# A change to a kernel

A Trainium2 kernel in raw Bass. Each change is traced through the code before it is run; then its result is given, and at the end why.

## The kernel

This version passes the check below. Parts that the changes do not touch are left out, as marked.

~~~python
from contextlib import ExitStack, contextmanager
import numpy as np
import concourse.bass as bass
from concourse import mybir
from concourse.alu_op_type import AluOpType as ALU
F32, BF16 = mybir.dt.float32, mybir.dt.bfloat16
I32, I16 = mybir.dt.int32, mybir.dt.int16
ACT = mybir.ActivationFunctionType
AX = mybir.AxisListType.X
P = 128
J = 4
CHUNK = P * J
WIN = 32
HEADS, HD = 4, 32
ROW = P + HEADS
SLOTS = 8
TILE = 125
BLK = 2 * TILE
BS = 5
PAIR = 2
GROUP = 4
SPAN = PAIR * GROUP
PER_BLOCK = P // SPAN
PER_SUPER = P // GROUP
BATCH = 16
PER_BATCH = BATCH // GROUP
PLACES = 3
# ... lines 28 to 30 left out
MASK = 2.0**64
def gnn_program(nc, x, src, dst, edge_attr, edge_weight, W0s, W1s, bns, W_node, W_edge, a, out):
    N, E = x.shape[0], src.shape[0]
    LAYERS, FE = W0s.shape[0], edge_attr.shape[1]
    CH = -(-E // CHUNK)
    GRP = -(-CH // P)
    FULL, TAIL = (CH - 1) // P, (CH - 1) % P
    LAST = E - (CH - 1) * CHUNK
    NP = N + WIN
    NBLK, NT = N // BLK, N // TILE
    BITERS = NBLK // BS
    NWIN = -(-N // WIN)
    HI = -(-N // P)
    NLAST = N - (HI - 1) * P
    HE = HI + HI % 2
    NPAIR = N // PAIR
    NSUPER = -(-NPAIR // P)
# ... lines 48 to 64 stand in the diff
            return ctx.enter_context(nc.sbuf_tensor(name, shape, dt))
        def sem(name):
            return ctx.enter_context(nc.semaphore(name))
        def dram(name, shape, dt=F32):
            return nc.dram_tensor(name, shape, dt).ap()
        adjacency = dram("adjacency", (HI, P, HI * P))
        h_rows = dram("h_rows", (N, P))
        att_rows = dram("att_rows", (N, ROW))
        x1_rows = dram("x1_rows", (N, P))
        deg_row = dram("deg_row", (1, N))
        base_rows = dram("base_rows", (2 * GRP, P))
        idx_all = sb("idx_all", [P, CH, J], I32)
        dst_rel = sb("dst_rel", [P, CH, J])
        mid = sb("mid", [P, NP])
        PLACE = HI * P
        ARENA = max((PLACES + 1) * PLACE, 8 * GRP * CHUNK, 3 * NP + SLOTS * J * ROW)
        arena = sb("arena", [P, ARENA])
        scratch = sb("scratch", [P, 2 * CHUNK + 18 * P + 20 * P])
# ... lines 83 to 87 left out
        HOT = (P + 7 * HE) * BATCH // 2
        work = sb("work", [P, max(6200, 2 * HOT + CHUNK + 3 * P // 2)])
        w0 = sb("w0", [P, LAYERS, P])
# ... lines 91 to 94 left out
        ident = sb("ident", [P, P])
# ... lines 96 to 98 left out
        iota_win = iota_blk[:, 0:WIN]
# ... lines 100 to 106 left out
        pair_node = sb("pair_node", [P, NSUPER])
# ... lines 108 to 112 left out
        pair_start = sb("pair_start", [P, NSUPER], I32)
        cut_at = sb("cut_at", [P, 3])
        below = sb("below", [P, NSUPER, 3])
        pair_deg = sb("pair_deg", [P, NSUPER, PAIR])
        bank = [ctx.enter_context(nc.psum_tensor(f"bank{i}", [P, 512], F32)) for i in range(8)]
        def cut(start, *shape, dt=F32, of=None):
            n = int(np.prod(shape))
            v = (work if of is None else of)[:, start:start + n]
            if dt != F32:
                v = v.bitcast(dt)
            if len(shape) == 2:
                v = v.rearrange("p (a b) -> p a b", b=shape[1])
            if len(shape) == 3:
                v = v.rearrange("p (a b c) -> p a b c", b=shape[1], c=shape[2])
            return v
        place = [cut(k * PLACE, HI, P, of=arena) for k in range(PLACES)]
        h_nodes = cut(ARENA - PLACE, HI, P, of=arena)
# ... lines 130 to 133 left out
        def nodes_of(b):
            return slice(b * P, min(b * P + P, N))
        def count_of(b):
            return min(P, N - b * P)
        def bcast(v, axis, n):
            v = v.unsqueeze(axis)
            return v.broadcast_to([*v.shape[:axis], n, *v.shape[axis + 1:]])
        def after(eng, s, n):
            if not isinstance(n, int) or n >= 1:
                eng.wait_ge(s, n)
# ... lines 144 to 163 left out
        hot = cut(0, 2, HOT).rearrange("p s n -> p (s n)").bitcast(BF16).rearrange("p (s n) -> p s n", s=2)
# ... lines 165 to 168 left out
        below_junk = cut(2 * HOT + CHUNK, 3 * P // 2).bitcast(BF16).rearrange("p (k n) -> p k n", k=3)
# ... lines 170 to 173 left out
        staged, below_set, x_in, split = sem("staged"), sem("below_set"), sem("x_in"), sem("split")
        STEPS, SPLITS = 6, 4
        dst_words = dst.rearrange("(e o) -> e o", o=1)
        src_words = src.rearrange("(e o) -> e o", o=1)
        weight_words = edge_weight.rearrange("(e o) -> e o", o=1)
        def gather_run(pool, s):
            pool.indirect_dma_start(
                out=run_int[:, s % 2, :], out_offset=None, in_=dst_words,
                in_offset=bass.IndirectOffsetOnAxis(ap=run_start[:, s:s + 1], axis=0)).then_inc(runs_in[s % 2], 16)
        def gather_pairs(pool, s):
            for kind, table, of in ((SRC, src_words, pair_ints), (DST, dst_words, pair_ints),
                                    (WGT, weight_words, pair_rows)):
                pool.indirect_dma_start(
                    out=of[:, s % 2, kind, :], out_offset=None, in_=table,
                    in_offset=bass.IndirectOffsetOnAxis(ap=pair_start[:, s:s + 1], axis=0)).then_inc(pairs_in[s % 2], 16)
        def count_chunks(act, s, max_row):
            after(act, chunks_counted, s - 1)
            nc.scalar.activation(junk[:, s % 2, 0:CH], max_row[:, 0:CH], ACT.Sign, bias=pair_edge[:, s:s + 1], scale=-1.0,
                                 accum_out=chunk_sum[:, s:s + 1]).then_inc(chunks_counted, 1)
        def count_run(act, s):
# ... lines 194 to 196 left out
            nc.scalar.activation(junk[:, s % 2, :], run_int[:, s % 2, :], ACT.Sign, bias=pair_edge[:, s:s + 1], scale=-1.0,
                                 accum_out=run_sum[:, s:s + 1]).then_inc(runs_counted, 1)
        def set_runs(dve, first, end, chain, n):
            here = slice(first, end)
# ... lines 201 to 207 left out
        def set_starts(dve, first, end, chain, n):
            here = slice(first, end)
# ... lines 210 to 277 left out
        step = cut(0, GRP, CHUNK, of=mid)
# ... lines 279 to 297 left out
        with nc.Block() as block:
# ... lines 299 to 347 left out
            def _(pool):
# ... lines 349 to 363 left out
                pool.affine_select(out=ident[:, :], in_=ident[:, :], compare_op=ALU.not_equal, fill=1.0,
                                   base=0, pattern=[[-1, P]], channel_multiplier=1).then_inc(s_const, 1)
                pool.affine_select(out=head_sel[:, :], in_=head_sel[:, :], compare_op=ALU.is_ge, fill=0.0,
                                   base=0, pattern=[[-HD, HEADS]], channel_multiplier=1).then_inc(s_const, 1)
                pool.wait_ge(s_const, 6)
                pool.affine_select(out=head_sel[:, :], in_=head_sel[:, :], compare_op=ALU.is_ge, fill=0.0,
                                   base=HD - 1, pattern=[[HD, HEADS]], channel_multiplier=-1).then_inc(s_const, 1)
# ... lines 371 to 471 left out
            def _(pe):
                pe.wait_ge(s_const, 10)
                pe.wait_ge(s_bases, 1)
                nc.tensor.transpose(bank[4][0:2 * GRP, 0:P], bs, ident[:, :]).then_inc(s_basetr, 1)
                pe.wait_ge(s_float, 1)
                k = 0
                for g in range(GRP):
                    for f in (src_f, dst_f):
                        for j in range(J):
# ... lines 481 to 483 left out
                            nc.tensor.transpose(bank[k % 4][:, 0:P], f[:, g, j::J], ident[:, :]).then_inc(s_tr, 1)
# ... lines 485 to 496 left out
        def phase():
            with ExitStack() as st:
                held = []
                def new(name, n=None):
                    got = [st.enter_context(nc.semaphore(name if n is None else f"{name}{k}")) for k in range(n or 1)]
                    held.extend(got)
                    return got if n else got[0]
# ... lines 504 to 524 left out
        LAND = 16 * J
        def gather_chunk(pool, chunk_idx, out_rows, landed, table, width):
            for j in range(J):
                pool.indirect_dma_start(
                    out=out_rows[:, j, 0:width], out_offset=None, in_=table,
                    in_offset=bass.IndirectOffsetOnAxis(ap=chunk_idx[:, j:j + 1], axis=0),
                ).then_inc(landed, 16)
        deg_tile = sb("deg_tile", [P, NT])
        deg_out, deg_landed = sem("deg_out"), sem("deg_landed")
        pool_go, gen_landed = sem("pool_go"), sem("gen_landed")
        rows_landed = [sem(f"rows_landed{u}") for u in range(SLOTS)]
        place_in = [sem(f"place_in{k}") for k in range(PLACES)]
# ... lines 537 to 539 left out
        gen_plain = gen_plain.rearrange("p j n -> p (j n)").bitcast(BF16).rearrange("p (j n) -> p j n", n=BLK)
        gen_weight = cut(0, CH, J, of=scratch)
        gen_dst = cut(scratch.shape[1] - CH * J // 2, CH * J // 2, of=scratch).bitcast(I16).rearrange("p (c j) -> p c j", j=J)
        gen_deg = cut(0, NP, of=arena)
        gen_rows = cut(NP, J, ROW, of=arena)
        sparse_rows = cut(0, RING, J, P)
        sparse_weight = cut(0, NCH, J, of=scratch)
        sparse_mark = cut(NCH * J, 2, J, WIN, of=scratch)
# ... lines 548 to 553 stand in the diff
        product_bank = bank[6:8]
        def load_base(c, least=0):
            return nc.values_load_multi_w_load_instructions(
                base_int[0:1, c:c + 1], engines=[mybir.EngineType.DVE], min_val=least, max_val=N - 1,
                skip_runtime_bounds_check_because="the chip clamps a chunk's first node to 0 and N - 1, and the wide flag "
                                                  "is set where the first of the sparse chunks lies too low")[1][0]
        def block_stats(b):
            nc.vector.bn_stats(stats[:, b, :], mid[:, nodes_of(b)])
        def load_place(sp, layer, b):
            sp.dma_start(place[b % PLACES].rearrange("p h d -> p (h d)"), adjacency[b]).then_inc(place_in[b % PLACES], 16)
# ... lines 564 to 575 left out
        def load_weights(sp):
            begin, full, part = (CH - 1) * CHUNK, LAST // J, LAST % J
            sp.dma_start(sparse_weight[:, 0:NCH - 1, :], edge_weight[FIRST_CH * CHUNK:begin].rearrange(
                "(c p j) -> p c j", p=P, j=J), allow_slow_non_contiguous=True).then_inc(weight_in, 16)
            if full:
                sp.dma_start(sparse_weight[0:full, NCH - 1, :], edge_weight[begin:begin + full * J].rearrange(
                    "(p j) -> p j", j=J), allow_slow_non_contiguous=True).then_inc(weight_in, 16)
            if part:
                sp.dma_start(sparse_weight[full:full + 1, NCH - 1, 0:part], edge_weight[begin + full * J:E].rearrange(
                    "(p j) -> p j", p=1), allow_slow_non_contiguous=True).then_inc(weight_in, 16)
        def aggregate(layer):
            first = layer == 0
            table = x if first else h_rows
            with phase() as new:
                high_ready, batch_ready = new("high_ready"), new("batch_ready")
                group_done, group_saved = new("group_done"), new("group_saved")
                place_out = new("place_out", PLACES)
                agg_done, agg_saved, product, saved = new("agg_done"), new("agg_saved"), new("product"), new("saved")
                deg_step, deg_done, weight_clear = new("deg_step"), new("deg_done"), new("weight_clear")
# ... lines 595 to 600 stand in the diff
                landed_before = LAND * layer * CH
                def first_product(pe, b):
                    pe.wait_ge(agg_saved, b + 1)
                    after(pe, saved, b - 1)
                    n = count_of(b)
                    nc.tensor.matmul(product_bank[b % 2][:, 0:n], w0[:, layer, :], mid[:, nodes_of(b)],
                                     start=True, stop=True).then_inc(product, 1)
                def save_aggregate(act, b):
                    act.wait_ge(agg_done, b + 1)
                    nc.scalar.copy(mid[:, nodes_of(b)], agg_bank[b % 2][:, 0:count_of(b)]).then_inc(agg_saved, 1)
                def add_self(dve, b):
                    dve.wait_ge(agg_done, b + 1)
                    here = mid[:, nodes_of(b)]
                    nc.vector.tensor_tensor(here, here, agg_bank[b % 2][:, 0:count_of(b)], ALU.add).then_inc(agg_saved, 1)
# ... lines 615 to 618 left out
                def mark_chunk(dve, c):
                    after(dve, summed, c - 1)
                    here = sparse_mark[:, c % 2]
                    nc.vector.tensor_tensor(here, bcast(iota_win, 1, J), bcast(dst_rel[:, FIRST_CH + c, :], 2, WIN),
                                            ALU.is_equal).then_inc(hot, 1)
                    dve.wait_ge(hot, c + 1)
                    nc.vector.tensor_tensor(here, here, bcast(sparse_weight[:, c, :], 2, WIN), ALU.mult).then_inc(marked, 1)
                def add_chunk(dve, c):
                    base = load_base(FIRST_CH + c, SUM_FROM)
                    dve.wait_ge(summed, c + 1)
                    after(dve, added, c)
                    here = sparse_sum[:, bass.ds(base - SUM_FROM, WIN)]
                    nc.vector.tensor_tensor(here, here, bank[c % 4][:, 0:WIN], ALU.add).then_inc(added, 1)
                def sum_chunk(pe, c):
                    k = c % RING
                    pe.wait_ge(sparse_in[k], LAND * ((layer - 1) * len(range(k, NCH, RING)) + c // RING + 1))
                    pe.wait_ge(marked, c + 1)
                    after(pe, added, c - 3)
                    for j in range(J):
# ... lines 638 to 643 stand in the diff
                    n = count_of(b)
                    nc.tensor.matmul(product_bank[b % 2][:, 0:n], w0[:, layer, :],
                                     sparse_sum[:, b * P - SUM_FROM:b * P - SUM_FROM + n], start=True, stop=True
                                     ).then_inc(product, 1)
                def save_product(act, b):
                    act.wait_ge(product, b + 1)
                    nc.scalar.copy(mid[:, nodes_of(b)], product_bank[b % 2][:, 0:count_of(b)]).then_inc(saved, 1)
                def stats_of(dve, b):
                    dve.wait_ge(saved, b + 1)
                    block_stats(b)
                def build_batch(dve, q):
# ... lines 655 to 659 left out
                    if q >= 2:
                        dve.wait_ge(group_done, PER_BATCH * (q - 1))
# ... lines 662 to 664 left out
                    nc.vector.tensor_tensor(by_two(high), bcast(high_iota[:, :].rearrange("p (n z) -> p n z", z=2), 1, BATCH),
                                            bcast(places[:, 1], 2, HE // 2), ALU.is_equal).then_inc(high_ready, 1)
# ... lines 667 to 669 left out
                    for k in range(3):
                        ins = nc.vector.tensor_tensor(
                            pair_hot[:, q % 2, k].rearrange("p w d (n z) -> p w d n z", z=2),
                            bcast(by_two(high), 2, PAIR),
                            bcast(staged_weights[:, s % 2, k, mine], 3, HE // 2), ALU.mult)
                    ins.then_inc(batch_ready, 1)
                with nc.Block() as block:
                    @block.sync
                    def _(sp):
# ... lines 679 to 689 stand in the diff
                                whole = (NSUPER - 1) * P * PAIR
                                sp.dma_start(deg_row[:, 0:whole].rearrange("o (s p k) -> p (o s) k", p=P, k=PAIR),
                                             pair_deg[:, 0:NSUPER - 1, :], allow_slow_non_contiguous=True
                                             ).then_inc(deg_out, 16)
                                sp.dma_start(deg_row[:, whole:].rearrange("o (p k) -> p (o k)", k=PAIR),
# ... lines 695 to 701 stand in the diff
                                    load_place(sp, layer, b)
                        with sp.Else():
                            if first:
                                sp.wait_ge(gen_added, CH * NBLK)
                                sp.sem_inc(deg_out, 16)
                                sp.dma_start(deg_row, gen_deg[0:1, 0:N]).then_inc(deg_out, 16)
                    @block.gpsimd
                    def _(pool):
                        wide = pool.value_load(wide_int[0:1, 0:1], min_val=0, max_val=1)
                        with pool.If(wide < 1):
                            if first:
                                pool.wait_ge(runs_set, 2)
                                for s in range(2, NSUPER):
# ... lines 715 to 723 stand in the diff
                                    after(pool, summed, c - RING + 1)
                                    gather_chunk(pool, idx_all[:, FIRST_CH + c, :], sparse_rows[:, c % RING],
                                                 sparse_in[c % RING], h_rows, P)
                        with pool.Else():
                            if not first:
                                pool.wait_ge(h_stored, 16 * H_STORES * layer)
                            with pool.Fori(0, CH) as c:
                                pool.wait_ge(gen_idx, c + 1)
                                pool.wait_ge(gen_free, c + 1)
                                pool.sem_inc(pool_go, 1)
                                gather_chunk(pool, idx[:, 0, :], gen_rows, gen_landed, table, P)
                    @block.vector
                    def _(dve):
# ... lines 737 to 749 stand in the diff
                                        dve.wait_ge(runs_counted, NSUPER)
                                        set_starts(dve, 2, NSUPER, deg_step, 1)
                                        nc.vector.memset(sparse_weight[:, :, :], 0.0).then_inc(weight_clear, 1)
# ... lines 753 to 765 stand in the diff
                                dve.wait_ge(weight_in, 16 * WEIGHT_LOADS)
                                dve.wait_ge(sum_set, 1)
                                mark_chunk(dve, 0)
                                mark_chunk(dve, 1)
                                for b in range(DENSE):
                                    for c in chunks_in(b):
                                        add_chunk(dve, c)
                                        if c + 2 < NCH:
# ... lines 774 to 779 left out
                        with dve.Else():
# ... lines 781 to 794 left out
                            with dve.Fori(0, CH) as c:
                                with dve.Fori(0, NBLK) as k:
                                    q = c * NBLK + k
                                    nc.vector.tensor_scalar(
                                        gen_rel, gen_dst[:, bass.ds(c, 1), :].rearrange("p c j -> p (c j)"),
                                        blk_start[:, bass.ds(k, 1)], None, ALU.subtract).then_inc(gen_rel_ready, 1)
# ... lines 801 to 814 left out
                                    dve.wait_ge(gen_added, q + 1)
                                dve.sem_inc(gen_free, 1)
                            for b in range(HI):
                                stats_of(dve, b)
                    @block.tensor
                    def _(pe):
                        wide = pe.value_load(wide_int[0:1, 0:1], min_val=0, max_val=1)
                        if first:
# ... lines 823 to 832 stand in the diff
                                            if g >= 3:
                                                pe.wait_ge(group_saved, g - 2)
                                            for j in range(min(GROUP, NPAIR - g * GROUP)):
                                                w = turn * GROUP + j
                                                for k3 in range(3):
                                                    ins = nc.tensor.matmul(
                                                        bank[g % 3][:, j * PAIR * HE:(j + 1) * PAIR * HE],
                                                        low_hot[:, q % 2, w, :],
# ... lines 841 to 858 stand in the diff
                                        k = b % PLACES
                                        pe.wait_ge(place_in[k], 16 * (loads_before(layer, k) + b // PLACES + 1))
                                        after(pe, agg_saved, b - 1)
                                        at = 0
                                        for c in chunks_in(b):
                                            end = spot(c) % HI + 1
                                            if end > at:
                                                ins = aggregate_block(b, place[k], at, end, HI - 1)
                                                at = end
                                            if at == HI:
                                                ins.then_inc(agg_done, 1)
                                                at = HI + 1
                                            sum_chunk(pe, c)
                                        if at < HI:
                                            aggregate_block(b, place[k], at, HI, HI - 1).then_inc(agg_done, 1)
# ... lines 874 to 877 left out
                        with pe.Else():
# ... lines 879 to 883 left out
                            if first:
                                for k in range(2 * GRP * J):
                                    g, j = divmod(k % (GRP * J), J)
                                    after(pe, gen_columns_kept, k - 3)
                                    nc.tensor.transpose(bank[k % 4][:, 0:P], (raw_w if k < GRP * J else dst_f)[:, g, j::J],
                                                        ident[:, :]).then_inc(gen_columns, 1)
                            with pe.Fori(0, CH) as c:
                                with pe.Fori(0, NBLK) as k:
                                    pe.wait_ge(gen_landed, c * LAND + (landed_before + LAND))
# ... lines 893 to 896 left out
                                    if first:
                                        for j in range(J):
                                            ins = nc.tensor.matmul(bank[1][:, 0:BLK], ones_b[:, :], gen_plain[:, j, :],
                                                                   start=(j == 0), stop=(j == J - 1))
                                    ins.then_inc(gen_summed, 1)
                            pe.wait_ge(gen_added, CH * NBLK)
                            pe.sem_inc(agg_saved, HI)
                            for b in range(HI):
                                first_product(pe, b)
                    @block.scalar
                    def _(act):
# ... lines 908 to 933 stand in the diff
                                                    below_junk[:, v, :], pair_rows[:, s % 2, REL, :], ACT.Sign,
# ... lines 935 to 944 stand in the diff
                                    save_product(act, b)
                        with act.Else():
                            for b in range(HI):
                                act.wait_ge(gen_turned, b + 1)
                                nc.scalar.copy(mid[:, nodes_of(b)], agg_bank[b % 2][:, 0:count_of(b)]).then_inc(gen_kept, 1)
                            if not first:
                                act.wait_ge(gen_landed, landed_before)
                            nc.scalar.copy(idx[:, 0, :], idx_all[:, 0, :]).then_inc(gen_idx, 1)
                            with act.Fori(1, CH) as c:
                                act.wait_ge(gen_landed, c * LAND + landed_before)
# ... lines 955 to 959 left out
        def fold_norm(dve, which, layer, n_stats, var_ready, std_ready, chain, folded):
# ... lines 961 to 967 left out
            nc.vector.tensor_scalar(small[:, 2:3], small[:, 1:2], BN_EPS, None, ALU.add).then_inc(var_ready, 1)
# ... lines 969 to 972 left out
            nc.vector.tensor_tensor(bn_shift[:, :], b, small[:, 5:6], ALU.subtract).then_inc(folded, 1)
# ... lines 974 to 980 left out
        def norm_wide(v, function):
            here = mid[:, wide_of(v)]
# ... lines 983 to 985 left out
        def second_product(layer):
            with phase() as new:
                var_ready, std_ready, chain, folded = new("var_ready"), new("std_ready"), new("chain"), new("folded")
                normed, product, saved_dve, saved_act = (new(n) for n in "normed product saved_dve saved_act".split())
                with nc.Block() as block:
# ... lines 991 to 1004 left out
                    def _(pe):
                        for v in range(NWIDE):
# ... lines 1007 to 1014 left out
                            nc.tensor.matmul(bank[v % 8][:, 0:width_of(v)], w1[:, layer, :], mid[:, wide_of(v)],
                                             start=True, stop=True).then_inc(product, 1)
                    @block.scalar
                    def _(act):
                        std(act, var_ready, std_ready)
                        act.wait_ge(folded, 1)
                        def save(v):
                            act.wait_ge(product, v + 1)
                            nc.scalar.copy(mid[:, wide_of(v)], bank[v % 8][:, 0:width_of(v)]).then_inc(saved_act, 1)
# ... lines 1024 to 1029 left out
                    def _(dve):
                        fold_norm(dve, 0, layer, HI, var_ready, std_ready, chain, folded)
                        kept = 0
                        for v in range(NWIDE):
                            if by_act(v):
                                dve.wait_ge(saved_act, v // 3 + 1)
                            else:
                                dve.wait_ge(product, v + 1)
                                nc.vector.tensor_copy(mid[:, wide_of(v)], bank[v % 8][:, 0:width_of(v)]).then_inc(saved_dve, 1)
# ... lines 1039 to 1117 left out
        def to_rows(xn):
            with phase() as new:
                var_ready, std_ready, chain, folded = new("var_ready"), new("std_ready"), new("chain"), new("folded")
                made, turned, added, res_landed = new("made"), new("turned"), new("added"), new("res_landed", BS)
                with nc.Block() as block:
# ... lines 1123 to 1126 left out
                    def _(act):
                        std(act, var_ready, std_ready)
                        act.wait_ge(folded, 1)
                        def f(b, s):
                            act.wait_ge(turned, b + 1)
                            nc.scalar.activation(slot_f[:, s, :], fblk(mid, b), ACT.Identity, bias=bn_shift[:, :],
                                                 scale=bn_scale[:, :]).then_inc(made, 1)
# ... lines 1134 to 1181 left out
        def layer_norm(xn):
            with phase() as new:
                chain, var_ready, std_ready = new("chain"), new("var_ready"), new("std_ready")
                normed, turned, kept, product, packed = (
# ... lines 1186 to 1291 left out
        def attention():
            with phase() as new:
# ... lines 1294 to 1330 left out
                with nc.Block() as block:
# ... lines 1332 to 1393 left out
                    def _(dve):
# ... lines 1395 to 1426 left out
                        def maximum(q, u):
# ... lines 1428 to 1430 left out
                            nc.vector.tensor_tensor_reduce(out=score[:, d, :], in0=score[:, d, :], in1=bank[d][:, :],
                                                           scale=1.0, scalar=0.0, op0=ALU.add, op1=ALU.max,
                                                           accum_out=top[:, d, 1:2]).then_inc(maxed, 1)
# ... lines 1434 to 1493 left out
                        def invert_row(b, half):
                            here = row_exp[:, b % 2, half * TILE:(half + 1) * TILE]
# ... lines 1496 to 1533 left out
                        def norm_row(b):
                            dve.wait_ge(row_step[b % 2], ROW_STEPS * (b // 2) + 9)
                            for t in range(2):
                                here = row_out[0:TILE, b % 2, t, :]
# ... lines 1538 to 1900 left out
        for layer in range(LAYERS):
# ... lines 1902 to 1926 left out
~~~

## The check

Each version is built for the chip and then run in the instruction-level simulator with its race detector on. The run must end, and the outputs must be finite and agree with the reference within bounds. A version can fail by a data race, a semaphore race, a deadlock, NaN or inf, wrong values, a read of memory that it has not written, or a refusal by the build. The simulator fills memory that was never written with NaN and refuses most reads of bytes that still belong to an earlier tile.

## Change 1, to the kernel above

~~~diff
--- before.py
+++ after.py
@@ -48,17 +48,22 @@
     NGROUP = -(-NPAIR // GROUP)
     NWIDE = -(-N // WIDE)
     NBATCH = -(-NPAIR // BATCH)
-    DENSE = HI - HI * 11 // 49
+    DENSE = (HI - HI * 11 // 49) // 2 * 2
     SPARSE_FROM = DENSE * P
     NCH = -(-E * (N - SPARSE_FROM) // (N * CHUNK)) + 4
     FIRST_CH = CH - NCH
+    BUILT = DENSE // 2
+    COUNTED = NSUPER - BUILT
+    FIRST_RING = 4 if DENSE >= 32 else 2
+    RING_FROM = DENSE - 1 - FIRST_RING * J
+    TAIL_FROM = RING_FROM - 2 * COUNTED
     SUM_FROM = SPARSE_FROM - BLK
     NSUM = N + WIN - SUM_FROM
     RING = 8
     PACE = CHUNK * N / E
     LEEWAY = 8
     READY = [min([c for c in range(CH) if (c + 1 - LEEWAY) * PACE - 1 >= (b + 1) * BLK] + [CH - 1]) for b in range(NBLK)]
-    assert N % (BLK * BS) == 0 and FE * 2 == P and CH > SLOTS and NSUPER >= 3 and LAST > P and FIRST_CH > 0 and SUM_FROM >= 0
+    assert N % (BLK * BS) == 0 and TAIL_FROM >= 3 and P * PAIR == 2 * P and FE * 2 == P and CH > SLOTS and NSUPER >= 3 and LAST > P and FIRST_CH > 0 and SUM_FROM >= 0
     ctx = ExitStack()
     with ctx:
         def sb(name, shape, dt=F32):
@@ -548,6 +553,15 @@
         sparse_sum = cut(NCH * J + 2 * J * WIN, NSUM, of=scratch)
         sparse_in = [sem(f"sparse_in{k}") for k in range(RING)]
         weight_in, h_stored = sem("weight_in"), sem("h_stored")
+        first_rows = cut(RING_FROM * P, FIRST_RING, J, P, of=mid)
+        first_mark = cut(NCH * J, 4, J, WIN, of=scratch)
+        tail_dst = cut(TAIL_FROM * P, COUNTED, P, dt=I32, of=mid)
+        tail_rel = cut((TAIL_FROM + COUNTED) * P, COUNTED, P, of=mid)
+        TURN_AT = 14
+        VISITS = -(-NCH // 2)
+        VISIT_FROM, VISIT_END = 4 * PER_BLOCK, (RING_FROM + 2) * PER_BLOCK
+        VISIT_AT = [VISIT_FROM + v * (VISIT_END - VISIT_FROM) // VISITS for v in range(VISITS)]
+        assert (NCH + 4 * WIN) * J <= 2 * CHUNK and 3 * COUNTED <= 20
         H_STORES = NWIDE + (N % WIDE > P and N % P > 0)
         WEIGHT_LOADS = 1 + (LAST >= J) + (LAST % J > 0)
         agg_bank = bank[4:6]
@@ -595,6 +609,9 @@
                 gen_turned, gen_kept = new("gen_turned"), new("gen_kept")
                 sum_set, hot, marked, summed, added = (
                     new(f"sparse_{n}") for n in "sum_set hot marked summed added".split())
+                first_in = new("first_in", FIRST_RING)
+                tail_in, tail_index, tail_counted = new("tail_in"), new("tail_index"), new("tail_counted")
+                rows_turned = new("rows_turned")
                 gen_ready, gen_summed, gen_added = new("gen_ready"), new("gen_summed"), new("gen_added")
                 gen_rel_ready, gen_idx, gen_free = new("gen_rel_ready"), new("gen_idx"), new("gen_free")
                 gen_clear, gen_columns, gen_columns_kept = new("gen_clear"), new("gen_columns"), new("gen_columns_kept")
@@ -638,6 +655,78 @@
                         ins = nc.tensor.matmul(bank[c % 4][:, 0:WIN], sparse_rows[:, k, j, :], sparse_mark[:, c % 2, j, :],
                                                start=(j == 0), stop=(j == J - 1))
                     ins.then_inc(summed, 1)
+                def chunks_of(v):
+                    return range(2 * v, min(2 * v + 2, NCH))
+                def mark_visit(dve, v):
+                    for c in chunks_of(v):
+                        after(dve, summed, c - 3)
+                        here = first_mark[:, c % 4]
+                        nc.vector.tensor_tensor(here, bcast(iota_win, 1, J), bcast(dst_rel[:, FIRST_CH + c, :], 2, WIN),
+                                                ALU.is_equal).then_inc(hot, 1)
+                    for c in chunks_of(v):
+                        here = first_mark[:, c % 4]
+                        dve.wait_ge(hot, c + 1)
+                        nc.vector.tensor_tensor(here, here, bcast(sparse_weight[:, c, :], 2, WIN), ALU.mult
+                                                ).then_inc(marked, 1)
+                def add_visit(dve, v):
+                    for c in chunks_of(v):
+                        base = load_base(FIRST_CH + c, SUM_FROM)
+                        dve.wait_ge(summed, c + 1)
+                        after(dve, added, c)
+                        here = mid[:, bass.ds(base, WIN)]
+                        bank_of = product_bank[(VISIT_AT[v] // PER_BLOCK + 1) % 2]
+                        nc.vector.tensor_tensor(here, here, bank_of[:, c % 2 * WIN:(c % 2 + 1) * WIN], ALU.add
+                                                ).then_inc(added, 1)
+                def sum_visit(pe, v):
+                    b = VISIT_AT[v] // PER_BLOCK
+                    after(pe, saved, b - 2)
+                    after(pe, added, 2 * v)
+                    for c in chunks_of(v):
+                        k = c % FIRST_RING
+                        pe.wait_ge(first_in[k], LAND * (c // FIRST_RING + 1))
+                        pe.wait_ge(marked, c + 1)
+                        for j in range(J):
+                            ins = nc.tensor.matmul(product_bank[(b + 1) % 2][:, c % 2 * WIN:(c % 2 + 1) * WIN],
+                                                   first_rows[:, k, j, :], first_mark[:, c % 4, j, :],
+                                                   start=(j == 0), stop=(j == J - 1))
+                        ins.then_inc(summed, 1)
+                def added_by(step):
+                    return min(NCH, 2 * len([at for at in VISIT_AT if at < step]))
+                def PAIRS_FREE(s):
+                    return 0 if s == 2 else (s - 3) * PER_SUPER + TURN_AT
+                def VISIT_FREE(v):
+                    back = v - FIRST_RING // 2
+                    return 1 if back < 0 else VISIT_AT[back]
+                def gather_visit(pool, v):
+                    for c in chunks_of(v):
+                        after(pool, summed, c - FIRST_RING + 1)
+                        gather_chunk(pool, idx_all[:, FIRST_CH + c, :], first_rows[:, c % FIRST_RING],
+                                     first_in[c % FIRST_RING], table, P)
+                def turn_last_rows(pe):
+                    for b in range(DENSE, HI):
+                        u, n = b - DENSE, count_of(b)
+                        ins = nc.tensor.transpose(bank[4 + u // 4][:, u % 4 * P:u % 4 * P + n], h_nodes[0:n, b, :],
+                                                  ident[0:n, 0:n])
+                    ins.then_inc(rows_turned, 1)
+                def keep_last_rows(act):
+                    act.wait_ge(rows_turned, 1)
+                    for b in range(DENSE, HI, 4):
+                        n = min(4 * P, N - b * P)
+                        ins = nc.scalar.copy(mid[:, b * P:b * P + n], bank[4 + (b - DENSE) // 4][:, 0:n])
+                    ins.then_inc(sum_set, 1)
+                def count_tail(act, i):
+                    s, v = BUILT + i // 3, i % 3
+                    if i == 0:
+                        act.wait_ge(below_set, 2)
+                    after(act, tail_counted, i - 2)
+                    act.wait_ge(tail_index, i // 3 + 1)
+                    nc.scalar.activation(below_junk[:, v, :], tail_rel[:, i // 3, :], ACT.Sign, bias=cut_at[:, v:v + 1],
+                                         scale=-1.0, accum_out=below[:, s, v:v + 1]).then_inc(tail_counted, 1)
+                def last_product(pe, b):
+                    after(pe, saved, b - 1)
+                    n = count_of(b)
+                    nc.tensor.matmul(product_bank[b % 2][:, 0:n], w0[:, layer, :], mid[:, nodes_of(b)],
+                                     start=True, stop=True).then_inc(product, 1)
                 def sparse_product(pe, b):
                     pe.wait_ge(added, NCH)
                     after(pe, saved, b - 1)
@@ -679,11 +768,11 @@
                         wide = sp.value_load(wide_int[0:1, 0:1], min_val=0, max_val=1)
                         with sp.If(wide < 1):
                             if first:
-                                for b in range(HI):
-                                    sp.wait_ge(group_saved, min(PER_BLOCK * (b + 1), NGROUP))
+                                for b in range(DENSE):
+                                    sp.wait_ge(group_saved, PER_BLOCK * (b + 1))
                                     sp.dma_start(adjacency[b], place[b % PLACES].rearrange("p h d -> p (h d)")
                                                  ).then_inc(place_out[b % PLACES], 16)
-                                    if b == HI // 2:
+                                    if b == 1:
                                         sp.wait_ge(weight_clear, 1)
                                         load_weights(sp)
                                 sp.wait_ge(deg_done, 1)
@@ -695,7 +784,7 @@
                                              pair_deg[0:NPAIR - (NSUPER - 1) * P, NSUPER - 1, :],
                                              allow_slow_non_contiguous=True).then_inc(deg_out, 16)
                                 for k in range(PLACES):
-                                    sp.wait_ge(place_out[k], 16 * len(range(k, HI, PLACES)))
+                                    sp.wait_ge(place_out[k], 16 * len(range(k, DENSE, PLACES)))
                             else:
                                 for b in range(PLACES, DENSE):
                                     sp.wait_ge(agg_done, b - PLACES + 1)
@@ -715,9 +804,22 @@
                                     pool.wait_ge(runs_counted, s - 1)
                                     gather_run(pool, s)
                                 pool.wait_ge(starts_set, 2)
-                                for s in range(2, NSUPER):
+                                for s in range(2, BUILT):
                                     pool.wait_ge(stage_turned, s - 1)
                                     gather_pairs(pool, s)
+                                    if s == 2:
+                                        for i in range(COUNTED):
+                                            pool.indirect_dma_start(
+                                                out=tail_dst[:, i, :], out_offset=None, in_=dst_words,
+                                                in_offset=bass.IndirectOffsetOnAxis(
+                                                    ap=pair_start[:, BUILT + i:BUILT + i + 1], axis=0)
+                                            ).then_inc(tail_in, 16)
+                                    for v in range(VISITS):
+                                        if PAIRS_FREE(s) <= VISIT_FREE(v) < PAIRS_FREE(s + 1):
+                                            gather_visit(pool, v)
+                                for v in range(VISITS):
+                                    if VISIT_FREE(v) >= PAIRS_FREE(BUILT):
+                                        gather_visit(pool, v)
                             else:
                                 pool.wait_ge(h_stored, 16 * H_STORES * layer)
                                 for c in range(NCH):
@@ -737,13 +839,31 @@
                         wide = dve.value_load(wide_int[0:1, 0:1], min_val=0, max_val=1)
                         with dve.If(wide < 1):
                             if first:
-                                for q in range(NBATCH):
+                                nc.vector.memset(mid[:, SUM_FROM:SPARSE_FROM], 0.0)
+                                nc.vector.memset(mid[:, N:], 0.0)
+                                for q in range(DENSE * PER_BLOCK // PER_BATCH):
                                     s, c = divmod(q, P // BATCH)
+                                    if q == VISIT_FROM // PER_BATCH - 2:
+                                        dve.wait_ge(weight_in, 16 * WEIGHT_LOADS)
+                                        dve.wait_ge(sum_set, 1)
+                                        mark_visit(dve, 0)
+                                        mark_visit(dve, 1)
+                                    for v in range(VISITS):
+                                        if VISIT_AT[v] // PER_BATCH + 2 == q:
+                                            add_visit(dve, v)
+                                            if v + 2 < VISITS:
+                                                mark_visit(dve, v + 2)
                                     build_batch(dve, q)
-                                    if 1 <= c < 4 and s + 1 < NSUPER:
+                                    if q == 10:
+                                        dve.wait_ge(tail_in, 16 * COUNTED)
+                                        for i in range(COUNTED):
+                                            nc.vector.tensor_scalar(tail_rel[:, i, :], tail_dst[:, i, :],
+                                                                    pair_node[:, BUILT + i:BUILT + i + 1], None,
+                                                                    ALU.subtract).then_inc(tail_index, 1)
+                                    if 1 <= c < 4 and s + 1 < BUILT:
                                         index_pairs(dve, s + 1, 2 * (c - 1))
                                         index_pairs(dve, s + 1, 2 * (c - 1) + 1)
-                                    if 6 <= c < 8 and s + 1 < NSUPER:
+                                    if 6 <= c < 8 and s + 1 < BUILT:
                                         split_weights(dve, s + 1, 2 * (c - 6))
                                         split_weights(dve, s + 1, 2 * (c - 6) + 1)
                                     if q == P // BATCH - 1:
@@ -753,13 +873,14 @@
                                     b = q * PER_BATCH // PER_BLOCK
                                     if q * PER_BATCH % PER_BLOCK == 8 and b >= 2:
                                         stats_of(dve, b - 2)
-                                dve.wait_ge(below_set, NSUPER)
+                                dve.wait_ge(below_set, BUILT)
+                                dve.wait_ge(tail_counted, 3 * COUNTED)
                                 nc.vector.tensor_tensor(pair_deg[:, :, :], below[:, :, 1:3], below[:, :, 0:2],
                                                         ALU.subtract).then_inc(deg_step, 1)
                                 dve.wait_ge(deg_step, 3)
                                 nc.vector.tensor_scalar(pair_deg[:, :, :], pair_deg[:, :, :], 0.5, None,
                                                         ALU.mult).then_inc(deg_done, 1)
-                                for b in range(((NBATCH - 1) * PER_BATCH - 8) // PER_BLOCK - 1, HI):
+                                for b in range(DENSE - 2, HI):
                                     stats_of(dve, b)
                             else:
                                 nc.vector.memset(sparse_sum[:, N - SUM_FROM:], 0.0)
@@ -823,10 +944,13 @@
                             pe.wait_ge(x_in, 32)
                         with pe.If(wide < 1):
                             if first:
-                                for b in range(HI + 2):
+                                turn_last_rows(pe)
+                                for b in range(DENSE + 2):
                                     for k in range(PER_BLOCK):
                                         g = b * PER_BLOCK + k
-                                        if g < NGROUP:
+                                        if g in VISIT_AT:
+                                            sum_visit(pe, VISIT_AT.index(g))
+                                        if g < DENSE * PER_BLOCK:
                                             q, turn = divmod(g, PER_BATCH)
                                             if turn == 0:
                                                 pe.wait_ge(batch_ready, q + 1)
@@ -841,18 +965,23 @@
                                                         pair_hot[:, q % 2, k3, w].rearrange("p d n -> p (d n)"),
                                                         start=(k3 == 0), stop=(k3 == 2))
                                             ins.then_inc(group_done, 1)
-                                            if g % PER_SUPER == 14 and g // PER_SUPER + 1 < NSUPER:
+                                            if g % PER_SUPER == TURN_AT and g // PER_SUPER + 1 < BUILT:
                                                 turn_pairs(pe, g // PER_SUPER + 1)
-                                        if k == 2 and 0 <= b - 2 < HI:
+                                        if k == 2 and 0 <= b - 2 < DENSE:
+                                            after(pe, added, added_by(g))
                                             first_product(pe, b - 2)
                                         d, i = b - 1, 4 * (k - 2)
-                                        if 0 <= d < HI and 0 <= i <= HI:
+                                        if 0 <= d < DENSE and 0 <= i <= HI:
                                             if k == 2:
-                                                pe.wait_ge(group_saved, min(PER_BLOCK * (d + 1), NGROUP))
+                                                pe.wait_ge(group_saved, PER_BLOCK * (d + 1))
                                                 after(pe, agg_saved, d - 1)
+                                                if d < 2:
+                                                    pe.wait_ge(sum_set, 1)
                                             ins = aggregate_block(d, place[d % PLACES], i, min(i + 4, HI + 1), HI)
                                             if i + 4 >= HI + 1:
                                                 ins.then_inc(agg_done, 1)
+                                for b in range(DENSE, HI):
+                                    last_product(pe, b)
                             else:
                                 for b in range(DENSE + 1):
                                     if b < DENSE:
@@ -908,26 +1037,31 @@
                         wide = act.value_load(wide_int[0:1, 0:1], min_val=0, max_val=1)
                         with act.If(wide < 1):
                             if first:
-                                for b in range(HI + 2):
+                                keep_last_rows(act)
+                                for b in range(DENSE + 2):
                                     for k in range(PER_BLOCK):
                                         g = b * PER_BLOCK + k
                                         s, ks = divmod(g, PER_SUPER)
-                                        if g < NGROUP:
+                                        if 0 <= g - 3 * PER_BLOCK - 4 < 3 * COUNTED:
+                                            count_tail(act, g - 3 * PER_BLOCK - 4)
+                                        if g < DENSE * PER_BLOCK:
                                             act.wait_ge(group_done, g + 1)
                                             if k == 0 and b >= PLACES:
                                                 act.wait_ge(place_out[b % PLACES], 16 * (b // PLACES))
                                                 act.wait_ge(agg_done, b - PLACES + 1)
-                                            n = PAIR * min(GROUP, NPAIR - g * GROUP)
+                                            n = PAIR * GROUP
                                             nc.scalar.copy(
                                                 place[b % PLACES][:, :, k * SPAN:k * SPAN + n],
                                                 bank[g % 3][:, 0:SPAN * HE].rearrange("p (d h) -> p h d", h=HE)[:, 0:HI, 0:n]
                                             ).then_inc(group_saved, 1)
                                             if s == 0 and 3 <= ks < 3 + NSUPER - 2:
                                                 count_run(act, ks - 1)
-                                            if ks == 16 and s + 1 < NSUPER:
+                                            if ks == 16 and s + 1 < BUILT:
                                                 stage_pairs(act, s + 1, batch_ready)
                                             if ks in (9, 10, 11):
                                                 v = ks - 9
+                                                if s == 2:
+                                                    act.wait_ge(tail_counted, 3 * COUNTED)
                                                 act.wait_ge(index_step, STEPS * s + 2)
                                                 after(act, below_set, s)
                                                 ins = nc.scalar.activation(
@@ -935,10 +1069,14 @@
                                                     bias=cut_at[:, v:v + 1], scale=-1.0, accum_out=below[:, s, v:v + 1])
                                                 if v == 2:
                                                     ins.then_inc(below_set, 1)
-                                        if k == 0 and 0 <= b - 2 < HI:
+                                        if k == 0 and 0 <= b - 2 < DENSE:
+                                            if b - 2 == RING_FROM:
+                                                act.wait_ge(added, NCH)
                                             save_aggregate(act, b - 2)
-                                        if k == 4 and 0 <= b - 2 < HI:
+                                        if k == 4 and 0 <= b - 2 < DENSE:
                                             save_product(act, b - 2)
+                                for b in range(DENSE, HI):
+                                    save_product(act, b)
                             else:
                                 nc.scalar.copy(sparse_sum[:, 0:N - SUM_FROM], mid[:, SUM_FROM:N]).then_inc(sum_set, 1)
                                 for b in range(HI):
~~~

### Trace

1. Hunks in order.
 - Constants: DENSE forced even; BUILT, COUNTED, FIRST_RING, RING_FROM, TAIL_FROM added.
 - Views: `first_rows`, `tail_dst`, `tail_rel` on `mid`; `first_mark` on `scratch`; the visit schedule.
 - Eight semaphores: `first_in`×4, three tail ones, `rows_turned`.
 - Helpers for visits, tail counts, last rows and last products.
 - SP: adjacency stored only to DENSE; weights loaded at b == 1.
 - Pool: pair gathers stop at BUILT; tail and visit gathers added.
 - DVE: two memsets, marks, adds, tail subtraction, longer stats tail.
 - PE: transposes into banks 4–6, visits into banks 6–7, last products.
 - ACT: copies, tail counts, a wait on `added`, last saves.

2. Sizes. E is not printed. HI*11//49 and N % 1250 == 0 suggest N = 6250, HI = 49. Then DENSE = 38, BUILT = 19, NSUPER = 25, COUNTED = 6, FIRST_RING = 4, RING_FROM = 21, TAIL_FROM = 9, SPARSE_FROM = 4864, SUM_FROM = 4614. With E near 200000, NCH = 91 and VISITS = 46; (91+128)*4 = 876 ≤ 1024. A matmul group uses 8*50 = 400 columns of a bank.

3. Do the `mid` views collide? `tail_dst` is blocks 9–14, `tail_rel` 15–20, the ring 21–36, that is columns 2688–4735. The memset covers 4614–4863, so 4614–4735 overlaps ring slot 3, row j = 3. Order: Pool waits `starts_set` 2 before any visit gather, and `set_starts(dve, 2, ...)` runs on DVE after q = 7, behind the memset in that strict FIFO. Ordered, assuming the omitted setup increments `starts_set` once.

4. Can `add_visit` write into the ring? Only when base < 4736, though the load allows 4614. With E = 200000 the first sparse chunk starts at edge 300*512 = 153600, about node 4800, with a spread of a few nodes; E = 150000 gives about 4779. E near 100000 would give about 4736, but then a chunk would span about 32 nodes, as wide as WIN. The overlap stays a data-dependent risk, not met at plausible sizes.

5. `first_mark` is 512 columns from 364, inside the first 1024 of `scratch`. `run_int` may lie there (its line is left out). DVE waits `runs_counted, NSUPER` at q = 7, and the first mark comes at q = 14. Slot reuse waits `summed` c-3, exactly the release of c-4.

6. Ring slots: the gather of c waits `summed` c-3, so c-4 is consumed. PE waits `LAND * (c // 4 + 1)`, 64 per round, with only one round in flight per semaphore. For `tail_in`, all 96 are awaited, so no partial count is trusted.

7. Banks 4–6: u = 0..10 puts transposes in 4, 5, 6. The last is `h_nodes[0:106, 48, :]` with `ident[0:106, 0:106]`. ACT waits `rows_turned`, copies 512, 512 and 362 columns, then raises `sum_set`. PE waits `sum_set` before `aggregate_block` for d < 2; bank 6 is next written by `first_product(0)`, later still. `x_in` is awaited before the transposes.

8. Product banks: a visit in step b writes bank (b+1)%2, last used by product b-3. `after(pe, saved, b - 2)` covers saves 0..b-3. The next product in that bank, b-1 at step b+1, waits `added_by(g)`. Two chunks in columns 0:32 and 32:64 run as complete groups one after the other. The Trainium skill says `first_mm` clears bits, not data, so the first chunk's finished sum survives. DVE reads are fenced by `after(pe, added, 2 * v)` before the next visit writes.

9. Cycle at the first trip? Marks 0 and 1 at q = 14 wait `weight_in`; SP loads after `group_saved` 32 and `weight_clear`, both from batches up to 7. Visit 0 is at g = 64, added at q = 18: batch 17 waits only `group_done` 64. Closed.

10. Middle trip: visit v needs the mark made at `VISIT_AT[v-2] // 4 + 2`. Two spacings are about 13 groups, so that q precedes the batch PE needs. The batch ahead of the add of v-1 waits for `group_done` at or below VISIT_AT[v-1], already issued. Pool's order places a visit after `gather_pairs(s)` only when VISIT_FREE(v) ≥ PAIRS_FREE(s), and VISIT_AT[v] is strictly later, so the turn precedes the sum.

11. Last trip: v = 45 is at 64 + 45*304//46 = 361, added at q = 92 before `build_batch(dve, 92)`. ACT reaches g = 368, saves that group, then waits `added, NCH`. Batch 91 needs only `group_done` 360, so DVE is not held. Ring blocks are overwritten only after that wait. At q = 90 `stats_of(20)` waits for `saved` 21, given at ACT g = 356; no loop closes.

12. Tail counts run at g = 52..69. `tail_index` arrives from DVE at q = 10, whose gathers follow `starts_set`. Are `below_junk` slots shared safely? i = 0 waits `below_set` 2, each reuse waits i-2, and s == 2 (g = 73) waits 18. Blocks 9–20 are first overwritten by `save_aggregate(9)` at step 11. `below` is filled for 0–18 by 19 `below_set` increments and for 19–24 by 18 tail counts; both are awaited before `pair_deg`. The operand meanings of `pair_node` and `cut_at` are in omitted lines.

13. Values for blocks 38–48: ACT puts transposed x there, DVE adds windows, and columns N onward plus 4614–4863 are zeroed. Base+32 cannot exceed NP = 6282. Junk added below 4864 is replaced by `save_aggregate(36)` and `(37)`. Memset before add on one engine has intervening DVE completions that are awaited (`hot`), so the stale-read warning does not bite.

14. Endings: `last_product(38)` waits `saved` 37, and PE already passed `added` NCH. In-loop stats reach 35; the tail range starts at DENSE-2 = 36. `place_out` totals match range(k, 38, 3). Later layers' printed `load_place` calls use only b < DENSE. Operands are legal: one PSUM input per DVE op, no Pool access to PSUM.

15. Forecast: no certain fault appears. The riskiest new access is the ring's block 36 shared with the zeroed window; the `starts_set` wait orders the memset, and the chunk bases near 4800 keep adds away. A smaller E or an unseen line would most likely show as a race. A pass is expected.

Verdict before the run: it passes the check (chance of passing: 80 in 100).

### Result

The version failed with a data race.

~~~text
PsumBankConflict: PSUM bank conflict (core 0): DVE READ(bank7) and the earlier PE WRITE(bank7) both use PSUM bank 7, partitions 0-31, and nothing orders them: the earlier instruction is PE instruction #989 and engine DVE is only synchronized with PE instructions through #985.
Prior Instruction I-6314 :  PE Matmult out=[dt.float32@bank7_set+32:[[512, 128], [1, 32]]] in=[dt.float32@scratch_set+600:[[5888, 128], [1, 32]], dt.float32@mid_set+3584:[[6282, 128], [1, 128]]] start_tensor_calc=False stop_tensor_calc=True tile_size=(128, 128) tile_position=(0, 0)  update:S[sparse_summed]++1
Current Instruction I-2336 : DVE TensorTensor out=[dt.float32@mid_set:R[DVE_tmp_2339][[6282, 128], [1, 32]]] in=[dt.float32@mid_set:R[DVE_tmp_2339][[6282, 128], [1, 32]], dt.float32@bank7_set:[[512, 128], [1, 32]]] op=AluOpType.add  update:S[sparse_added]++1
~~~

## Trying a fix

The message says that nothing orders DVE's `add_visit` read of columns 0:32 of bank 7 and PE matmul #989's earlier write of columns 32:64 of that bank. The writer's operand at column 3584 of `mid` is ring slot 1, j = 3, so it belongs to the odd, second chunk of a visit. `sum_visit` puts both chunks in one product bank and raises `summed` after each. The new line `dve.wait_ge(summed, c + 1)` releases the even chunk's read after the first increment, likely #985, with the second chunk's matmuls still running. Disjoint columns do not help: the Trainium skill's PSUM page makes bank and quadrant the unit of collision. DVE must wait for the visit's last `summed` before its first read. Waiting in `add_visit` keeps two chunks per bank; the odd chunk already waits that long. Visits and later products in that bank already wait on `added`.

~~~diff
--- before.py
+++ after.py
@@ -670,7 +670,7 @@
                                                 ).then_inc(marked, 1)
                 def add_visit(dve, v):
+                    dve.wait_ge(summed, chunks_of(v)[-1] + 1)
                     for c in chunks_of(v):
                         base = load_base(FIRST_CH + c, SUM_FROM)
-                        dve.wait_ge(summed, c + 1)
                         after(dve, added, c)
                         here = mid[:, bass.ds(base, WIN)]
~~~

The wait for the visit's last chunk orders all its matmuls before either read; the next writer waits on `added`. No cycle arises: both marks precede the visit, and neither the second sum nor its gather waits for the first add. The count is 2v+2, or `NCH` for a short last visit. The remaining risk is a later fault that this one hid, in the ring, the windows written into `mid` or the last blocks. Chance of passing: 82 in 100.

The patched version stopped with an error in the simulator.

~~~text
RuntimeError: Attempt to update semaphore #179 turned but it's being used by a software dma
~~~

### A second try, on top of the first

The first cause held: the bank 7 conflict is gone, and a fault that it hid shows. The message names semaphore #179, now `turned`, a name that `to_rows` and `layer_norm` among others take with `new` and raise from a compute engine. The change gives `first_in` and `tail_in` to Pool's `indirect_dma_start`, but takes them in `aggregate` with `new`. They are released when that phase closes, and a later phase likely gets the number of one as `turned`, while it is still bound to software DMA. All their increments are awaited, so a longer wait cannot cure it. The kernel's other printed semaphores for Pool gathers, `sparse_in`, `rows_landed` and `gen_landed`, come from `sem` and keep their numbers. The five new ones must too. Only layer 0 uses them, so their counts still start at zero.

~~~diff
--- before.py
+++ after.py
@@ -553,4 +553,6 @@
         sparse_sum = cut(NCH * J + 2 * J * WIN, NSUM, of=scratch)
         sparse_in = [sem(f"sparse_in{k}") for k in range(RING)]
+        first_in = [sem(f"first_in{k}") for k in range(FIRST_RING)]
+        tail_in = sem("tail_in")
         weight_in, h_stored = sem("weight_in"), sem("h_stored")
         first_rows = cut(RING_FROM * P, FIRST_RING, J, P, of=mid)
@@ -610,6 +612,5 @@
                 sum_set, hot, marked, summed, added = (
                     new(f"sparse_{n}") for n in "sum_set hot marked summed added".split())
-                first_in = new("first_in", FIRST_RING)
-                tail_in, tail_index, tail_counted = new("tail_in"), new("tail_index"), new("tail_counted")
+                tail_index, tail_counted = new("tail_index"), new("tail_counted")
                 rows_turned = new("rows_turned")
                 gen_ready, gen_summed, gen_added = new("gen_ready"), new("gen_summed"), new("gen_added")
~~~

With the five semaphores held for the whole kernel, no later phase can take their numbers, and every increment and wait on them stays as written. The cost is five more semaphores live in all later phases. The Trainium skill's overview gives 256 for a NeuronCore; #179 suggests room, but the largest phase is not printed. Since the run reached a later phase, the layer-0 schedule looks sound; wrong values or a later fault could remain. Chance of passing: 85 in 100.

The patched version passed the check.

The last run confirms both hunks: the first ended the bank conflict, the second the semaphore error. It was not run on a chip. The patch cures both, giving up the overlap of the even chunk's add with the odd chunk's matmuls. "other printed semaphores for Pool gathers" is false: `runs_in` and `pairs_in` serve them too, and their creation is left out. That a compute engine raises `turned`, and that `layer_norm` takes it with `new`, guesses at left-out lines.

## Why change 1 failed

Two rules decide the case. By the Trainium skill's PSUM page, engines must be kept apart per bank and quadrant, so each matmul group in a reader's bank and quadrant has to be ordered before or after the read. Before the change, `add_chunk` read `bank[c % 4]` and neighbouring chunks never shared a bank, so a wait per chunk was enough.

The second rule comes from the simulator's error: a semaphore that software DMA increments may not be updated by an instruction of another kind later, while it is still bound to software DMA, under whatever name its number then carries. A phase hands its numbers back when its `ExitStack` closes. Before the change, Pool's chunk gathers in `aggregate` used `gen_landed` in the wide branch of every layer and `sparse_in` in the other branch of the later layers, both taken once with `sem`. The message does not say which earlier semaphore had number 179; that it was one of the five rests on the second patch, which moved only those and passed. All their increments are awaited, and the runs do not show whether a chip would fail on the reuse.

On a chip, by that page, an overlap raises `PSUM_COLLISION` and can corrupt the read; whether the two overlap in time is not run.

The trace in hindsight. Step 8 went wrong. It noted the two chunks in columns 0:32 and 32:64, but asked only whether the second group's `first_mm` spoils the first's data, then closed with "DVE reads are fenced by `after(pe, added, 2 * v)` before the next visit writes". That orders the next visit, not the second chunk of the same visit. Setting c = 0 in `dve.wait_ge(summed, c + 1)` gives 1, while PE's matmuls for chunk 1 wait only on `first_in` and `marked`, neither of which waits for that read.

Step 1 counted the eight new semaphores but did not ask which of them software DMA raises or how long each is held. The printed `new` calls and Pool's gathers show that five are raised by software DMA and end with the phase; that this is refused is known from the second run.

Step 2's NCH of 91 rested on a guessed E. The first message's `scratch_set+600` gives `first_mark` at 600 - 128 - 96 = 376, so NCH = 94 and VISITS = 47. In step 5 `first_mark` therefore starts at 376, not 364. Step 11's last visit is v = 46, still at 361. These corrections change no verdict.

Step 4 named a data-dependent overlap; the patched version keeps those lines and its run did not meet it.

To carry over. When a change packs two matmul groups into one PSUM bank and signals after each, check that each group in that bank and quadrant is ordered before or after every read there, because disjoint columns do not separate TensorE writes from VectorE reads. When it adds a semaphore for a software DMA, check also that no later phase can take the number over for an instruction of another kind.
